# A change to a kernel

A Trainium2 kernel in raw Bass. Each change is traced through the code before it is run; then its result is given, and at the end why.

## The inputs

From the reference program:

~~~python
kernel_name = 'mk_gnn_resnorm_d1_gnn_r8_74b01e'
_drawn_inputs = setup_inputs
def setup_inputs(seed: int=0):
    np.random.seed(seed)
    _w = jnp.asarray
    def _rec_inputs():
        import jax
        import jax.numpy as jnp
        _gk = jax.random.key(seed)
        x = -8.776e-05 + 1 * jax.random.normal(jax.random.fold_in(_gk, 1), (6250, 256), jnp.float32)
        src = jax.random.randint(jax.random.fold_in(_gk, 2), (100000,), 0, 6250, jnp.int32)
        dst = jax.random.randint(jax.random.fold_in(_gk, 3), (100000,), 0, 6250, jnp.int32)
        _o = jnp.argsort(dst, stable=True)
        src = src[_o]
        dst = dst[_o]
        edge_type_16 = jax.random.randint(jax.random.fold_in(_gk, 12), (100000,), 0, 16, jnp.int32)
        edge_weight1 = jax.random.uniform(jax.random.fold_in(_gk, 13), (100000, 1), jnp.float32, 0.0, 0.999998)
        return (x, src, dst, edge_type_16, edge_weight1)
    x, src, dst, edge_type_16, edge_weight1 = _rec_inputs()
    def _L0_gnn_setup():
        import jax, jax.numpy as jnp
        import numpy as np
        N_NODES = 2500
        N_EDGES = 40000
        NUM_RELS = 16
        IN_FEAT = 256
        OUT_FEAT = 256
        key = jax.random.key(seed)
        k_h, k_w, k_n, k_s, k_d, k_r = jax.random.split(key, 6)
        h = jax.random.normal(k_h, (N_NODES, IN_FEAT), dtype=jnp.float32)
        weight = jax.random.normal(k_w, (NUM_RELS, IN_FEAT, OUT_FEAT), dtype=jnp.float32)
        norm = jax.random.uniform(k_n, (N_EDGES, 1), dtype=jnp.float32)
        src = jax.random.randint(k_s, (N_EDGES,), 0, N_NODES, dtype=jnp.int32)
        dst = jax.random.randint(k_d, (N_EDGES,), 0, N_NODES, dtype=jnp.int32)
        rel_type = jax.random.randint(k_r, (N_EDGES,), 0, NUM_RELS, dtype=jnp.int32)
        return {'h': h, 'weight': weight, 'norm': norm, 'src': src, 'dst': dst, 'rel_type': rel_type}
    _L0_gnn_all = _L0_gnn_setup()
    _L0_gnn_in = {k: v for k, v in _L0_gnn_all.items() if k in ('weight',)}
    del _L0_gnn_all
    return {'x': x, 'src': src, 'dst': dst, 'edge_type_16': edge_type_16, 'edge_weight1': edge_weight1, 'L0_gnn_weight': _L0_gnn_in['weight']}
def setup_inputs(seed=0):
    import zlib
    import numpy as np
    out = dict(_drawn_inputs(seed))
    spreads = {}
    factors = {}
    for name, (base, spread) in spreads.items():
        noise = np.random.default_rng([zlib.crc32(name.encode()), seed]).standard_normal(out[name].shape)
        drawn = base * np.exp(spread * noise) if base else spread * noise
        out[name] = jnp.asarray(drawn.astype(out[name].dtype))
    for name, factor in factors.items():
        out[name] = (out[name] * factor).astype(out[name].dtype)
    return out
~~~

## The kernel

This version passes the check below. Parts that the changes do not touch are left out, as marked.

~~~python
import concourse.bass as bass
from concourse import mybir
from contextlib import ExitStack
P = 128
EPS = 1e-5
BLOCK = 14
SEG = (3, 3, 4, 4)
def after(eng, sem, value):
    if not isinstance(value, int) or value > 0:
        eng.wait_ge(sem, value)
def resnorm_gnn(nc, x_cols, weight, src_lanes, rel_lanes, dst_lanes, norm_lanes,
                dst_blocks, out):
    f32, f32r, i32, bf16 = mybir.dt.float32, mybir.dt.float32r, mybir.dt.int32, mybir.dt.bfloat16
    ALU, ACT, AX = mybir.AluOpType, mybir.ActivationFunctionType, mybir.AxisListType
    NODES, F = out.shape
    RELS = 2 * weight.shape[0]
    TILES = x_cols.shape[1] // P
    HALVES = F // P
    PAIRS = RELS // 2
    STAGES = len(SEG)
    STAGE_RELS = RELS // STAGES
    STAGE_PAIRS = PAIRS // STAGES
    STAGE_ROWS = TILES * P * STAGE_RELS
    REL_BITS = STAGE_RELS.bit_length() - 1
    CHUNKS = src_lanes.shape[1]
    BLOCKS = CHUNKS // BLOCK
    SEG_START = [sum(SEG[:s]) for s in range(STAGES + 1)]
    GMAX = max(SEG)
    GROUPS = STAGES * BLOCKS
    RING = 4
    NAMED = 2 * RING
    ROUNDS = 7
    ROUND_GROUPS = BLOCKS // ROUNDS
    XRING = 4
    VALUES = 7
    BATCH_BLOCKS = 4
    SORT_BATCHES = BLOCKS // BATCH_BLOCKS
    VCOLS = VALUES * BLOCK
    SLICE = 8
    SCOLS = SLICE * STAGES * BLOCK
    BATCH = 4
    BATCHES = TILES // BATCH
    TROW = STAGE_RELS * F
    LAST = NODES - (TILES - 1) * P
    CONSTS = 10 + STAGES
    assert BLOCKS == ROUNDS * ROUND_GROUPS == SLICE * ROUNDS
    assert ROUND_GROUPS == NAMED
    assert TILES % (2 * BATCH) == 1 and RELS * TILES * P * P < 1 << 24 and SEG_START[-1] == BLOCK
    table = nc.dram_tensor("table", [STAGES * STAGE_ROWS, F], f32).ap()
    first_dram = nc.dram_tensor("first_dram", [BLOCKS, 1], i32).ap()
    further_dram = nc.dram_tensor("further_dram", [BLOCKS, 1], i32).ap()
    table_tiles = table.rearrange("(t p r) f -> t p (r f)", p=P, r=STAGE_RELS)
    xc = x_cols.rearrange("(h p) n -> p h n", p=P)
    PARTS = [(0, 3, 7), (0, 7, 4), (1, 1, 8),
             (1, 5, 8), (1, 1, 1), (2, 1, 7),
             (2, 5, 8), (2, 1, 2), (3, 1, 6),
             (3, 5, 8), (3, 1, 3)]
    STEPS = STAGES * TILES
    assert [sum(n * k for q, n, k in PARTS if q == s) for s in range(STAGES)] == [TILES] * STAGES
    PARTS.append((STAGES, 1, 1))
    LEAD = 2
    LOOP = [3, 6, 9]
    LAST_ROUND = [[(p, 0, u) for p in parts for u in range(PARTS[p][2])] for parts in ((4, 5), (7, 8), (10,))]
    def beside_groups(s, it):
        if not isinstance(it, int) or it < ROUNDS - 2:
            return [(LOOP[s], it, u) for u in range(PARTS[LOOP[s]][2])]
        return LAST_ROUND[s] if it == ROUNDS - 2 else []
    SLOT_START = [0] + [sum(n * k for _, n, k in PARTS[1:p]) % XRING for p in range(1, len(PARTS))]
    def slot(part, u):
        return (SLOT_START[part] + u) % XRING
    def slot_next(part, u):
        return (u + 1) % PARTS[0][2] % XRING if part == 0 else slot(part, u + 1)
    def slot_uses(part, b):
        return len(range((b - SLOT_START[part]) % XRING, PARTS[part][2], XRING))
    def step(part, it, u):
        b = slot(part, u)
        before = sum(n * k for _, n, k in PARTS[:part])
        used = sum(PARTS[p][1] * slot_uses(p, b) for p in range(part))
        return before + PARTS[part][2] * it + u, used + slot_uses(part, b) * it + u // XRING
    def advance(part, it, u, by):
        u += by
        while u >= PARTS[part][2]:
            u -= PARTS[part][2]
            if not isinstance(it, int) or it + 1 < PARTS[part][1]:
                it = it + 1
            elif part + 1 < len(PARTS):
                part, it = part + 1, 0
            else:
                return None
        return part, it, u
    STAGE_END_USES = [[sum(n * slot_uses(p, b) for p, (q, n, _) in enumerate(PARTS) if q <= s) for b in range(XRING)]
                      for s in range(STAGES)]
    ctx = ExitStack()
    with ctx:
        def sb(name, shape, dt):
            return ctx.enter_context(nc.sbuf_tensor(name, shape, dt))
        def sem(name):
            return ctx.enter_context(nc.semaphore(name))
# ... lines 99 to 103 left out
        w_raw = rows[:, :, :].rearrange("p (a s) (h n) -> p a (s h n)", a=4, h=2)
        W_RING = 4
# ... lines 106 to 110 left out
        PAD = RING * GMAX
# ... lines 112 to 124 left out
        first = sb("first", [1, GROUPS], i32)
# ... lines 126 to 143 left out
        def part(k, dt=f32, n=1):
            view = flat[:, k * CHUNKS:(k + n) * CHUNKS]
            return view if dt == f32 else view.bitcast(dt)
        src_i, rel_i, dst_i, norm_f = part(0, i32), part(1, i32), part(2, i32), part(3)
        key_i, low_i, srow_i, row_i, dlow_i, dhi_i, pack_i = (part(k, i32) for k in range(4, 11))
# ... lines 149 to 155 left out
        moved = part(4, n=VALUES).rearrange("p (b v c) -> p b v c", v=VALUES, c=BLOCK)
        high_f, packed_i, mlow_i, mdst_f, mnorm_f = part(11), part(12, i32), part(13, i32), part(14), part(15)
        dst_g = flat[0:BLOCKS, 13 * CHUNKS:13 * CHUNKS + BLOCK * P].bitcast(i32)
        hot = lane_hot[:, :, :, :].rearrange("p a n c -> p (a n c)")[:, 0:BLOCKS * STAGES * BLOCK].rearrange(
            "p (b q c) -> p b q c", q=STAGES, c=BLOCK)
        PIECE = TILES * P // (2 * ROUNDS)
        residual = [stage[:, b, 0:HALVES * PIECE].rearrange("p (h n) -> p h n", h=HALVES) for b in range(2)]
        stats = sb("stats", [P, 2, BATCH, 6], f32)
        mean_var = sb("mean_var", [P, 2, BATCH, 2], f32)
        std = sb("std", [P, 2, BATCH], f32)
        rstd = sb("rstd", [P, 2, BATCH], f32)
        shift = sb("shift", [P, 2, BATCH], f32)
        out_sb = rows[:, 0:2 * BATCH, :]
        psum = ctx.enter_context(nc.psum_tensor("psum", [P, 8, 2 * F], f32))
        bank = [psum[:, k, :] for k in range(8)]
        SUM_BANKS = 4
        w_in = [sem(f"w_in{k}") for k in range(W_RING)]
        x_in = [sem(f"x_in{b}") for b in range(XRING)]
        stored = [sem(f"stored{b}") for b in range(XRING)]
        gathered = [sem(f"gathered{b}") for b in range(RING * GMAX)]
        w_hi_done, w_lo_done = sem("w_hi_done"), sem("w_lo_done")
        x_hi_done, x_lo_done = sem("x_hi_done"), sem("x_lo_done")
        bank_done, evac_done = sem("bank_done"), sem("evac_done")
        edges_in, dst_g_in = sem("edges_in"), sem("dst_g_in")
        residual_in, residual_done = [sem("residual_in0"), sem("residual_in1")], sem("residual_done")
        made, consts, span_done, span_out, ranges_in = sem("made"), sem("consts"), sem("span_done"), sem("span_out"), sem("ranges_in")
        sort_steps = sem("sort_steps")
        hot_done, totals_done, late_done = sem("hot_done"), sem("totals_done"), sem("late_done")
        ranked_done = sem("ranked_done")
        slots_done, lanes_done = sem("slots_done"), sem("lanes_done")
        placed_done, permuted, moved_done, sorted_done = sem("placed_done"), sem("permuted"), sem("moved_done"), sem("sorted_done")
# ... lines 187 to 191 left out
        sum_first, sum_more = sem("sum_first"), sem("sum_more")
        all_added, acc_done, turned = sem("all_added"), sem("acc_done"), sem("turned")
        stats_done, aggr_done, std_done, rstd_done = sem("stats_done"), sem("aggr_done"), sem("std_done"), sem("rstd_done")
        shift_done, stats_seen = sem("shift_done"), sem("stats_seen")
        norm_dve, norm_act = sem("norm_dve"), sem("norm_act")
        out_done = [sem("out_done0"), sem("out_done1")]
        block = ctx.enter_context(nc.Block())
        def col(t, i, n=1):
            return t[:, bass.ds(i, n)]
        def chunk(s, beta, j=0):
            return BLOCKS * SEG_START[s] + SEG[s] * beta + j
        def gather_uses(s, u, it, j):
            per_round = ROUND_GROUPS // RING
            return sum(ROUNDS * per_round for n in SEG[:s] if n > j) + per_round * it + u // RING
        @block.sync
        def _(sp):
            def load_x(part, it, u):
                m, _ = step(part, it, u)
                b = slot(part, u)
                tile = m % TILES if isinstance(m, int) else m - PARTS[part][0] * TILES
                sp.dma_start(x_raw[:, b], xc[:, :, bass.ds(tile * P, P)]).then_inc(x_in[b], 16)
            def next_use(part, it, u):
                distance = XRING
                if part == 0 and u + XRING >= PARTS[0][2]:
                    distance = PARTS[0][2] - u + u % XRING
                return advance(part, it, u, distance)
            def run(part, it):
                for u in range(PARTS[part][2]):
                    m, _ = step(part, it, u)
                    after(sp, x_lo_done, m + 1)
                    use = next_use(part, it, u)
                    if use is not None:
                        load_x(*use)
                    after(sp, evac_done, STAGE_PAIRS * (m + 1))
                    sp.dma_start(table_tiles[bass.ds(m, 1)].rearrange("a p n -> (a p) n"),
                                 stage[:, slot(part, u)]).then_inc(stored[slot(part, u)], 16)
            def run_part(part):
                rounds = PARTS[part][1]
                if rounds > 1:
                    with sp.Fori(0, rounds - 1) as it:
                        run(part, it)
                run(part, rounds - 1)
            load_x(0, 0, 0)
            for k in range(PAIRS):
                if k >= W_RING:
                    sp.wait_ge(w_lo_done, k - W_RING + 1)
                sp.dma_start(w_raw[:, k % W_RING], weight[k]).then_inc(w_in[k % W_RING], 16)
                if 0 < k < XRING:
                    load_x(0, 0, k)
            run(0, 0)
            sp.wait_ge(span_done, 4)
            sp.dma_start(first_dram[:, :], span[:, 0:1]).then_inc(span_out, 16)
            sp.dma_start(further_dram[:, :], further_col[:, :]).then_inc(span_out, 16)
            sp.wait_ge(span_out, 32)
            sp.dma_start(first_all[:, :], first_dram.rearrange("g a -> a g").to_broadcast([P, BLOCKS])).then_inc(ranges_in, 16)
            for s in range(STAGES):
                sp.dma_start(first[:, s * BLOCKS:(s + 1) * BLOCKS], first_dram.rearrange("g a -> a g")).then_inc(ranges_in, 16)
                sp.dma_start(further[:, s * BLOCKS:(s + 1) * BLOCKS], further_dram.rearrange("g a -> a g")).then_inc(ranges_in, 16)
            run(0, 1)
            run(0, 2)
            run_part(1)
            for part in range(LEAD, len(PARTS) - 1):
                run_part(part)
            def load_residual(i, b):
                after(sp, residual_done, i - 1)
                sp.dma_start(residual[b], xc[:, :, bass.ds(i * PIECE, PIECE)]).then_inc(residual_in[b], 16)
            for b in range(XRING):
                sp.wait_ge(stored[b], 16 * STAGE_END_USES[STAGES - 1][b])
            load_residual(0, 0)
            load_residual(1, 1)
            with sp.Fori(1, ROUNDS) as it:
                load_residual(2 * it, 0)
                load_residual(2 * it + 1, 1)
            def store_out(q, b):
                sp.wait_ge(norm_dve, (BATCH // 2) * (q + 1))
                sp.wait_ge(norm_act, (BATCH // 2) * (q + 1))
                sp.dma_start(out[bass.ds(q * BATCH * P, BATCH * P), :].rearrange("(t p) f -> p t f", p=P),
                             out_sb[:, b * BATCH:(b + 1) * BATCH, :]).then_inc(out_done[b], 16)
            with sp.Fori(0, BATCHES // 2) as i:
                store_out(2 * i, 0)
                store_out(2 * i + 1, 1)
            sp.wait_ge(norm_dve, (BATCH // 2) * BATCHES + 1)
            sp.dma_start(out[(TILES - 1) * P:NODES, :], out_sb[0:LAST, 0, :]).then_inc(out_done[0], 16)
            sp.wait_ge(out_done[0], 16 * (BATCHES // 2 + 1))
            sp.wait_ge(out_done[1], 16 * (BATCHES // 2))
        @block.gpsimd
        def _(pool):
            pool.memset(ones_b[:, :], 1.0).then_inc(made, 1)
            pool.memset(later_b[:, :], -1.0).then_inc(made, 1)
            pool.memset(ident[:, :], 0.0).then_inc(made, 1)
            pool.wait_ge(made, 3)
            pool.affine_select(out=later_b[:, :], in_=later_b[:, :], compare_op=ALU.is_ge, fill=0.0, base=0,
                               pattern=[[-1, P]], channel_multiplier=1).then_inc(consts, 1)
            pool.affine_select(out=ident[:, :], in_=ident[:, :], compare_op=ALU.not_equal, fill=1.0, base=0,
                               pattern=[[-1, P]], channel_multiplier=1).then_inc(consts, 1)
            for s in range(STAGES):
                pool.memset(need[:, s:s + 1], float(SEG_START[s + 1] * P if s + 1 < STAGES else 0)).then_inc(consts, 1)
            pool.iota(slot_b[:, :], pattern=[[1, BLOCK]], base=0, channel_multiplier=0,
                      allow_small_or_imprecise_dtypes=True).then_inc(consts, 1)
# ... lines 291 to 300 left out
            def split_rest(m, b):
                pool.wait_ge(x_hi_done, m + 1)
                pool.tensor_tensor(x_split[:, b, 1], x_raw[:, b], x_split[:, b, 0].bitcast(f32),
                                   ALU.subtract).then_inc(x_lo_done, 1)
            split_rest(0, 0)
            for part in range(LEAD + 1):
                def run(it):
                    for u in range(PARTS[part][2]):
                        m, _ = step(part, it, u)
                        split_rest(m + 1, slot_next(part, u))
                if part == 1:
                    with pool.Fori(0, PARTS[1][1]) as it:
                        run(it)
                else:
                    for it in range(PARTS[part][1]):
                        run(it)
            def wait_tables(s):
                for b in range(XRING):
                    pool.wait_ge(stored[b], 16 * STAGE_END_USES[s][b])
            def gather(s, it, u, stages):
                beta = ROUND_GROUPS * it + u
                after(pool, lo_done, BLOCKS * s + beta - RING + 1)
                pool.wait_ge(row_now_done, BLOCKS * s + beta + 1)
                pool.sem_inc(pool_passed, 1)
                for j in range(SEG[s]):
                    k = (u % RING) * GMAX + j
                    pool.indirect_dma_start(
                        out=rows[:, k, :], out_offset=None, in_=table[0:stages * STAGE_ROWS, :],
                        in_offset=bass.IndirectOffsetOnAxis(ap=row_now[:, u * GMAX + j:u * GMAX + j + 1], axis=0),
                    ).then_inc(gathered[k], 16)
            pool.wait_ge(late_done, 1)
            is_late = pool.value_load(late[0:1, 0:1], min_val=0, max_val=1)
            def segment(s, stages):
                wait_tables(stages - 1)
                if s == 0:
                    for u in range(ROUND_GROUPS):
                        gather(s, 0, u, stages)
                with pool.Fori(1 if s == 0 else 0, ROUNDS) as it:
                    for u in range(ROUND_GROUPS):
                        gather(s, it, u, stages)
            with pool.If(is_late > 0):
                for s in range(STAGES - 1):
                    segment(s, STAGES)
            with pool.If(is_late < 1):
                for s in range(STAGES - 1):
                    segment(s, s + 1)
            segment(STAGES - 1, STAGES)
        @block.scalar
        def _(act):
            for dst_t, src_t in ((rel_i, rel_lanes), (src_i, src_lanes), (dst_i, dst_lanes), (norm_f, norm_lanes)):
                act.dma_start(dst_t, src_t[:, :]).then_inc(edges_in, 16)
            act.dma_start(dst_g, dst_blocks[:, :]).then_inc(dst_g_in, 16)
            def split_leading(m, b, used):
                act.wait_ge(x_in[b], 16 * (used + 1))
                after(act, bank_done, STAGE_PAIRS * (m - 2))
                nc.scalar.activation(x_split[:, b, 0], x_raw[:, b], ACT.Copy).then_inc(x_hi_done, 1)
            def transform(part, it, u):
                m, used = step(part, it, u)
                if PARTS[part][1] == 1 and u + 1 == PARTS[part][2]:
                    m_next, used_next = step(part + 1, 0, 0)
                elif u + 1 < PARTS[part][2]:
                    m_next, used_next = step(part, it, u + 1)
                else:
                    m_next, used_next = step(part, it + 1, 0)
                split_leading(m_next, slot_next(part, u), used_next)
                b = slot(part, u)
                after(act, stored[b], 16 * used)
                for k in range(STAGE_PAIRS):
                    act.wait_ge(bank_done, STAGE_PAIRS * m + k + 1)
                    nc.scalar.activation(stage[:, b, k * 2 * F:(k + 1) * 2 * F],
                                         bank[(b % 2) * STAGE_PAIRS + k], ACT.Copy).then_inc(evac_done, 1)
            split_leading(0, 0, 0)
            for k in range(PAIRS):
                act.wait_ge(w_in[k % W_RING], 16 * (k // W_RING + 1))
                nc.scalar.activation(w_split[:, 0, k].rearrange("p h n -> p (h n)"), w_raw[:, k % W_RING],
                                     ACT.Copy).then_inc(w_hi_done, 1)
            for it in range(PARTS[0][1]):
                for u in range(PARTS[0][2]):
                    transform(0, it, u)
            def keep_moved(q, b):
                act.wait_ge(permuted, BATCH_BLOCKS * (q + 1))
                nc.scalar.activation(moved[:, bass.ds(q * BATCH_BLOCKS, BATCH_BLOCKS)].rearrange("p b v c -> p (b v c)"),
                                     bank[SUM_BANKS + b][:, 0:BATCH_BLOCKS * VCOLS], ACT.Copy).then_inc(moved_done, 1)
            with act.Fori(0, 7) as it:
                for half in range(2):
                    transform(1, it, 2 * half)
                    transform(1, it, 2 * half + 1)
                    keep_moved(2 * it + half, half)
            def name_rows(c, r):
                act.copy(row_now[:, r * GMAX:(r + 1) * GMAX], col(row_s, c, GMAX)).then_inc(row_now_done, 1)
                act.copy(norm_now[:, r * GMAX:(r + 1) * GMAX], col(norm_s, c, GMAX)).then_inc(norm_now_done, 1)
                act.copy(off_now[:, r * GMAX:(r + 1) * GMAX], col(off_s, c, GMAX)).then_inc(off_now_done, 1)
            def scale(s, it, u):
                beta = ROUND_GROUPS * it + u
# ... lines 395 to 397 left out
                for j in range(SEG[s]):
                    k = (u % RING) * GMAX + j
                    act.wait_ge(gathered[k], 16 * (gather_uses(s, u, it, j) + 1))
                    nc.scalar.activation(msg[:, u % 2, 0, j, :], rows[:, k, :], ACT.Copy,
                                         scale=norm_now[:, u * GMAX + j:u * GMAX + j + 1]).then_inc(hi_done, 1)
                if isinstance(beta, int) and beta + RING >= BLOCKS and s + 1 < STAGES:
                    c = chunk(s + 1, beta + RING - BLOCKS)
                else:
                    c = chunk(s, beta + RING)
                name_rows(c, (u + RING) % NAMED)
# ... lines 408 to 415 left out
            def segment(s, beside):
                def run(it):
                    steps = beside_groups(s, it) if beside else []
                    for u in range(ROUND_GROUPS):
                        scale(s, it, u)
                        if u < len(steps):
                            transform(*steps[u])
                if s == 0:
                    run(0)
                with act.Fori(1 if s == 0 else 0, ROUNDS - 2) as it:
                    run(it)
                run(ROUNDS - 2)
                run(ROUNDS - 1)
            with act.If(is_late > 0):
                for part in range(LEAD + 1, len(PARTS) - 1):
                    if PARTS[part][1] > 1:
                        with act.Fori(0, PARTS[part][1]) as it:
                            for u in range(PARTS[part][2]):
                                transform(part, it, u)
                    else:
                        for u in range(PARTS[part][2]):
                            transform(part, 0, u)
                for s in range(STAGES - 1):
                    segment(s, False)
            with act.If(is_late < 1):
                for s in range(STAGES - 1):
                    segment(s, True)
            segment(STAGES - 1, False)
            def normalise(q, b, uses, tiles):
                act.wait_ge(aggr_done, q * BATCH + tiles)
                nc.scalar.activation(std[:, b, 0:tiles], mean_var[:, b, 0:tiles, 1], ACT.Sqrt,
                                     bias=eps[:, 0:1]).then_inc(std_done, 1)
                if tiles == 1:
                    return
                if uses is not None:
                    act.wait_ge(out_done[b], 16 * uses)
                act.wait_ge(shift_done, q + 1)
                for t in range(1, BATCH, 2):
                    nc.scalar.activation(out_sb[:, b * BATCH + t, :], bank[b * BATCH + t][:, 0:F], ACT.Identity,
                                         bias=shift[:, b, t:t + 1], scale=rstd[:, b, t:t + 1]).then_inc(norm_act, 1)
            normalise(0, 0, None, BATCH)
            normalise(1, 1, None, BATCH)
            with act.Fori(1, BATCHES // 2) as i:
                normalise(2 * i, 0, i, BATCH)
                normalise(2 * i + 1, 1, i, BATCH)
            normalise(BATCHES, 0, BATCHES // 2, 1)
        @block.vector
        def _(dve):
            chain = [0]
            def link(instruction):
                chain[0] += 1
                instruction.then_inc(sort_steps, 1)
                dve.wait_ge(sort_steps, chain[0])
            def next_rest(part, it, u):
                m, _ = step(part, it, u)
                b = slot_next(part, u)
                dve.wait_ge(x_hi_done, m + 2)
                nc.vector.tensor_tensor(x_split[:, b, 1], x_raw[:, b], x_split[:, b, 0].bitcast(f32),
                                        ALU.subtract).then_inc(x_lo_done, 1)
            for k in range(PAIRS):
                dve.wait_ge(w_hi_done, k + 1)
                nc.vector.tensor_tensor(w_split[:, 1, k].rearrange("p h n -> p (h n)"), w_raw[:, k % W_RING],
                                        w_split[:, 0, k].rearrange("p h n -> p (h n)").bitcast(f32),
                                        ALU.subtract).then_inc(w_lo_done, 1)
            def blocks(t):
                return t.rearrange("p (b c) -> p b c", c=BLOCK)
            V = nc.vector
            dve.wait_ge(edges_in, 16 * 4)
            dve.wait_ge(w_lo_done, PAIRS)
            dve.wait_ge(consts, CONSTS)
            link(V.memset(goes_on, 1.0))
# ... lines 487 to 491 left out
            dve.wait_ge(dst_g_in, 16)
            V.tensor_reduce(span[:, 0:1], dst_g, AX.X, ALU.min).then_inc(span_done, 1)
            V.tensor_reduce(span[:, 1:2], dst_g, AX.X, ALU.max).then_inc(span_done, 1)
            dve.wait_ge(span_done, 2)
# ... lines 496 to 565 left out
                def seg(t):
                    return t.rearrange("p (b c) -> p b c", c=BLOCK)[:, :, SEG_START[s]:SEG_START[s + 1]]
                def summing(t):
                    return t[:, BLOCKS * SEG_START[s]:BLOCKS * SEG_START[s + 1]].rearrange("p (b c) -> p b c", c=SEG[s])
# ... lines 570 to 591 left out
            def lane_is(offsets, b, n, opened):
                V.tensor_tensor(onehot[:, b, 0:n, :],
                                lane[:, :].rearrange("p (a n) -> p a n", a=1).to_broadcast([P, n, P]),
                                offsets.rearrange("p (g a) -> p g a", a=1).to_broadcast([P, n, P]),
                                ALU.is_equal).then_inc(opened, 1)
            def add_window(node, b):
                place = acc[:, :, bass.ds(node, P)]
                V.tensor_tensor(place, place, psum[:, SUM_BANKS + HALVES * b:SUM_BANKS + HALVES * (b + 1), 0:P],
                                ALU.add).then_inc(acc_done, 1)
            def open_group(g, slot, n):
                dve.wait_ge(off_now_done, g + 1)
                lane_is(off_now[:, slot * GMAX:slot * GMAX + n], slot % 2, n, onehot_first)
            def split_group(s, it, u):
                beta = ROUND_GROUPS * it + u
                for j in range(SEG[s]):
                    dve.wait_ge(hi_done, chunk(s, beta, j + 1))
                    k = (u % RING) * GMAX + j
                    split = V.scalar_tensor_tensor(out=msg[:, u % 2, 1, j, :], in0=rows[:, k, :],
                                                   scalar=norm_now[:, u * GMAX + j:u * GMAX + j + 1],
                                                   in1=msg[:, u % 2, 0, j, :].bitcast(f32),
                                                   op0=ALU.mult, op1=ALU.subtract)
                split.then_inc(lo_done, 1)
            def find_group(g):
                node = dve.value_load(first[0:1, bass.ds(g, 1)], min_val=0, max_val=NODES - 1)
                windows = dve.value_load(further[0:1, bass.ds(g, 1)], min_val=0, max_val=TILES - 1)
                return node, windows, dve.snap(more) + g
# ... lines 618 to 634 left out
            def add_residual(it, b, u):
                g = BLOCKS * (STAGES - 1) + ROUND_GROUPS * it + u
                added = dve.snap(more) + g
                dve.wait_ge(residual_in[b], 16 * (it + 1))
                dve.wait_ge(acc_done, added)
                place = acc[:, :, bass.ds((2 * it + b) * PIECE, PIECE)]
                V.tensor_tensor(place, place, residual[b], ALU.add).then_inc(residual_done, 1)
                dve.wait_ge(residual_done, 2 * it + b + 1)
            def group(s, it, u):
                g = BLOCKS * s + ROUND_GROUPS * it + u
                begins = isinstance(g, int) and g == 0
                if not begins:
                    place = find_group(g - 1)
                split_group(s, it, u)
                if not begins:
                    finish_group(g - 1, (u - 1) % NAMED, *place)
                n = max(SEG[s], SEG[min(s + 1, STAGES - 1)]) if u == ROUND_GROUPS - 1 else SEG[s]
                open_group(g + 1, (u + 1) % NAMED, n)
            dve.wait_ge(x_lo_done, step(LEAD + 1, 0, 0)[0] + 1)
            is_late = dve.value_load(late[0:1, 0:1], min_val=0, max_val=1)
            open_group(0, 0, SEG[0])
            def segment(s, beside):
                def run(it):
                    steps = beside_groups(s, it) if beside else []
                    for u in range(ROUND_GROUPS):
                        group(s, it, u)
                        if u < len(steps):
                            next_rest(*steps[u])
                        if s == STAGES - 1 and u in (3, 7):
                            add_residual(it, u // 4, u)
                if s == 0:
                    run(0)
                with dve.Fori(1 if s == 0 else 0, ROUNDS - 2) as it:
                    run(it)
                run(ROUNDS - 2)
                run(ROUNDS - 1)
            with dve.If(is_late > 0):
                for part in range(LEAD + 1, len(PARTS) - 1):
                    if PARTS[part][1] > 1:
                        with dve.Fori(0, PARTS[part][1]) as it:
                            for u in range(PARTS[part][2]):
                                next_rest(part, it, u)
                    else:
                        for u in range(PARTS[part][2]):
                            next_rest(part, 0, u)
                for s in range(STAGES - 1):
                    segment(s, False)
            with dve.If(is_late < 1):
                for s in range(STAGES - 1):
                    segment(s, True)
            segment(STAGES - 1, False)
            finish_group(GROUPS - 1, NAMED - 1, *find_group(GROUPS - 1))
            dve.wait_ge(acc_done, dve.snap(more) + GROUPS)
            dve.sem_inc(all_added, 1)
            def normalise(q, b, uses, tiles):
                for t in range(tiles):
                    dve.wait_ge(turned, q * BATCH + t + 1)
                    nc.vector.bn_stats(stats[:, b, t, :], bank[b * BATCH + t][:, 0:F]).then_inc(stats_done, 1)
                dve.wait_ge(stats_done, q * BATCH + tiles)
                dve.sem_inc(stats_seen, 1)
                for t in range(tiles):
                    nc.vector.bn_aggr(mean_var[:, b, t, :], stats[:, b, t, :]).then_inc(aggr_done, 1)
                dve.wait_ge(std_done, q + 1)
                nc.vector.reciprocal(rstd[:, b, 0:tiles], std[:, b, 0:tiles]).then_inc(rstd_done, 1)
                dve.wait_ge(rstd_done, q + 1)
                nc.vector.scalar_tensor_tensor(out=shift[:, b, 0:tiles], in0=mean_var[:, b, 0:tiles, 0], scalar=-1.0,
                                               in1=rstd[:, b, 0:tiles], op0=ALU.mult, op1=ALU.mult).then_inc(shift_done, 1)
                if uses is not None:
                    dve.wait_ge(out_done[b], 16 * uses)
                for t in range(0, tiles, 2):
                    nc.vector.tensor_scalar(out_sb[:, b * BATCH + t, :], bank[b * BATCH + t][:, 0:F],
                                            mean_var[:, b, t, 0:1], rstd[:, b, t:t + 1],
                                            ALU.subtract, ALU.mult).then_inc(norm_dve, 1)
            normalise(0, 0, None, BATCH)
            normalise(1, 1, None, BATCH)
            with dve.Fori(1, BATCHES // 2) as i:
                normalise(2 * i, 0, i, BATCH)
                normalise(2 * i + 1, 1, i, BATCH)
            normalise(BATCHES, 0, BATCHES // 2, 1)
        @block.tensor
        def _(pe):
            PRODUCTS = ((0, 0), (0, 1), (1, 0))
            def transform(part, it, u):
                s, b = PARTS[part][0], slot(part, u)
                m, _ = step(part, it, u)
                pe.wait_ge(x_lo_done, m + 1)
                back = 1 if u == 0 and part <= 1 and isinstance(it, int) else 2
                for k in range(STAGE_PAIRS):
                    pair = STAGE_PAIRS * s + k
                    if part == 0 and it == 0 or (u == 0 and k == 0):
                        pe.wait_ge(w_lo_done, pair + 1)
                    after(pe, evac_done, STAGE_PAIRS * (m - back) + k + 1)
                    steps = [(a, c, h) for a, c in PRODUCTS for h in range(HALVES)]
                    for n, (a, c, h) in enumerate(steps):
                        last = nc.tensor.matmul(bank[(b % 2) * STAGE_PAIRS + k], x_split[:, b, a, h],
                                                w_split[:, c, pair, h], start=n == 0, stop=n == len(steps) - 1)
                    last.then_inc(bank_done, 1)
            for u in range(PARTS[0][2]):
                transform(0, 0, u)
            pe.wait_ge(hot_done, STAGES)
            for i in range(BLOCKS // SLICE):
                b = SUM_BANKS + 2 * (i % 2)
                after(pe, ranked_done, i - 1)
                slice_hot = hot[:, i * SLICE:(i + 1) * SLICE].rearrange("p b q c -> p (b q c)")
                nc.tensor.matmul(bank[b][:, 0:SCOLS], ones_b[:, :], slice_hot, start=True, stop=True)
                nc.tensor.matmul(bank[b + 1][:, 0:SCOLS], later_b[:, :], slice_hot,
                                 start=True, stop=True).then_inc(totals_done, 1)
                if i < PARTS[0][2]:
# ... lines 743 to 745 left out
            def permute(q, b, which):
                if which[0] == 0:
                    after(pe, moved_done, q - 1)
                for e in which:
                    pe.wait_ge(placed_done, BATCH_BLOCKS * q + e + 1)
                    for c in range(BLOCK):
                        last = nc.tensor.matmul(bank[SUM_BANKS + b][:, e * VCOLS:(e + 1) * VCOLS],
                                                lane_hot[:, e % 2, :, c],
                                                placed[:, e % 2, :, :, c].rearrange("p v s -> p (v s)"),
                                                start=c == 0, stop=c == BLOCK - 1, skip_group_check=True)
                    last.then_inc(permuted, 1)
            def sort_round(it):
                for half in range(2):
                    permute(2 * it + half, half, (0, 1))
                    transform(1, it, 2 * half)
                    permute(2 * it + half, half, (2, 3))
                    transform(1, it, 2 * half + 1)
# ... lines 763 to 768 left out
            pe.reg_mov(more, 0)
            def sum_group(b, n, done):
                for j in range(n):
                    for h in range(HALVES):
                        for a in range(2):
                            last = nc.tensor.matmul(psum[:, SUM_BANKS + HALVES * b + h, 0:P],
                                                    msg[:, b, a, j, h * P:(h + 1) * P],
                                                    onehot[:, b, j, :], start=j == 0 and a == 0,
                                                    stop=j == n - 1 and a == 1)
                last.then_inc(done, 1)
            def group(s, it, u):
                g = BLOCKS * s + ROUND_GROUPS * it + u
                windows = pe.value_load(further[0:1, bass.ds(g, 1)], min_val=0, max_val=TILES - 1)
                pe.wait_ge(lo_done, g + 1)
                sum_group(u % 2, SEG[s], sum_first)
                with pe.If(windows > 0):
                    with pe.Fori(1, windows + 1):
                        pe.reg_add(more, more, 1)
                        pe.wait_ge(onehot_more, pe.snap(more))
                        sum_group(u % 2, SEG[s], sum_more)
            pe.wait_ge(moved_done, SORT_BATCHES)
            pe.wait_ge(ranges_in, 16 * (1 + 2 * STAGES))
            pe.wait_ge(late_done, 1)
            is_late = pe.value_load(late[0:1, 0:1], min_val=0, max_val=1)
            def segment(s, beside):
                def run(it):
                    steps = beside_groups(s, it) if beside else []
                    for u in range(ROUND_GROUPS):
                        if u < len(steps):
                            transform(*steps[u])
                        group(s, it, u)
                with pe.Fori(0, ROUNDS - 2) as it:
                    run(it)
                run(ROUNDS - 2)
                run(ROUNDS - 1)
            with pe.If(is_late > 0):
                for part in range(LEAD + 1, len(PARTS) - 1):
                    if PARTS[part][1] > 1:
                        with pe.Fori(0, PARTS[part][1]) as it:
                            for u in range(PARTS[part][2]):
                                transform(part, it, u)
                    else:
                        for u in range(PARTS[part][2]):
                            transform(part, 0, u)
                for s in range(STAGES - 1):
                    segment(s, False)
            with pe.If(is_late < 1):
                for s in range(STAGES - 1):
                    segment(s, True)
            segment(STAGES - 1, False)
            def turn(q, b, tiles, first):
                for t in range(tiles):
                    if not first:
                        pe.wait_ge(norm_act if t % 2 else norm_dve, (BATCH // 2) * (q - 2) + t // 2 + 1)
                    for h in range(HALVES):
                        last = nc.tensor.transpose(bank[b * BATCH + t][:, h * P:(h + 1) * P],
                                                   acc[:, h, bass.ds((q * BATCH + t) * P, P)], ident[:, :])
                    last.then_inc(turned, 1)
            pe.wait_ge(consts, CONSTS)
            pe.wait_ge(all_added, 1)
            for q in range(BATCHES):
                turn(q, q % 2, BATCH, q < 2)
            turn(BATCHES, 0, 1, False)
def kernel(x, src, dst, edge_type_16, edge_weight1, L0_gnn_weight):
    import numpy as np
    import concourse.bacc as bacc
    from concourse.bass_utils import run_bass_kernel_spmd
    x, w = np.asarray(x), np.asarray(L0_gnn_weight)
    nodes, feats = x.shape
    rels = w.shape[0]
    edges = np.asarray(src).shape[0]
    tiles = -(-nodes // P)
    chunks = -(-edges // (P * BLOCK)) * BLOCK
    x_rows = np.concatenate([x, np.zeros((tiles * P - nodes, feats), x.dtype)])
    def padded(a, fill):
        a = np.asarray(a).reshape(-1)
        return np.concatenate([a, np.full(chunks * P - edges, fill, a.dtype)])
    def lanes(a):
        return np.ascontiguousarray(a.reshape(chunks, P).T)
    dst_flat = padded(dst, nodes - 1)
    arrays = {
        "x_cols": np.ascontiguousarray(x_rows.T),
        "weight": np.ascontiguousarray(w.reshape(rels // 2, 2, feats // P, P, feats).transpose(0, 3, 2, 1, 4))
                    .reshape(rels // 2, P, -1),
        "src_lanes": lanes(padded(src, 0)),
# ... lines 854 to 859 left out
    args = [nc.dram_tensor(n, a.shape, mybir.dt.from_np(a.dtype), kind="ExternalInput").ap()
            for n, a in arrays.items()]
    out = nc.dram_tensor("out", (nodes, feats), mybir.dt.float32, kind="ExternalOutput").ap()
# ... lines 863 to 866 left out
~~~

## The check

Each version is built for the chip and then run in the instruction-level simulator with its race detector on. The run must end, and the outputs must be finite and agree with the reference within bounds. A version can fail by a data race, a semaphore race, a deadlock, NaN or inf, wrong values, a read of memory that it has not written, or a refusal by the build. The simulator fills memory that was never written with NaN and refuses most reads of bytes that still belong to an earlier tile.

## Change 1, to the kernel above

~~~diff
--- before.py
+++ after.py
@@ -38,7 +38,9 @@
     VCOLS = VALUES * BLOCK
     SLICE = 8
     SCOLS = SLICE * STAGES * BLOCK
-    BATCH = 4
+    BATCH = 8
+    BY_VECTOR = (0, 1)
+    BY_SCALAR = tuple(t for t in range(BATCH) if t not in BY_VECTOR)
     BATCHES = TILES // BATCH
     TROW = STAGE_RELS * F
     LAST = NODES - (TILES - 1) * P
@@ -168,6 +170,9 @@
         out_sb = rows[:, 0:2 * BATCH, :]
         psum = ctx.enter_context(nc.psum_tensor("psum", [P, 8, 2 * F], f32))
         bank = [psum[:, k, :] for k in range(8)]
+        def turned_tile(b, t):
+            n = b * BATCH + t
+            return bank[n // 2][:, n % 2 * F:(n % 2 + 1) * F]
         SUM_BANKS = 4
         w_in = [sem(f"w_in{k}") for k in range(W_RING)]
         x_in = [sem(f"x_in{b}") for b in range(XRING)]
@@ -215,8 +220,10 @@
                 if part == 0 and u + XRING >= PARTS[0][2]:
                     distance = PARTS[0][2] - u + u % XRING
                 return advance(part, it, u, distance)
-            def run(part, it):
+            def run(part, it, weights=PAIRS):
                 for u in range(PARTS[part][2]):
+                    if weights + u < PAIRS:
+                        load_weight(weights + u)
                     m, _ = step(part, it, u)
                     after(sp, x_lo_done, m + 1)
                     use = next_use(part, it, u)
@@ -231,14 +238,16 @@
                     with sp.Fori(0, rounds - 1) as it:
                         run(part, it)
                 run(part, rounds - 1)
+            def load_weight(k):
+                after(sp, w_lo_done, k - W_RING + 1)
+                sp.dma_start(w_raw[:, k % W_RING], weight[k]).then_inc(w_in[k % W_RING], 16)
             load_x(0, 0, 0)
-            for k in range(PAIRS):
-                if k >= W_RING:
-                    sp.wait_ge(w_lo_done, k - W_RING + 1)
-                sp.dma_start(w_raw[:, k % W_RING], weight[k]).then_inc(w_in[k % W_RING], 16)
-                if 0 < k < XRING:
+            for k in range(W_RING):
+                load_weight(k)
+                if k > 0:
                     load_x(0, 0, k)
-            run(0, 0)
+            run(0, 0, W_RING)
+            run(0, 1)
             sp.wait_ge(span_done, 4)
             sp.dma_start(first_dram[:, :], span[:, 0:1]).then_inc(span_out, 16)
             sp.dma_start(further_dram[:, :], further_col[:, :]).then_inc(span_out, 16)
@@ -247,7 +256,6 @@
             for s in range(STAGES):
                 sp.dma_start(first[:, s * BLOCKS:(s + 1) * BLOCKS], first_dram.rearrange("g a -> a g")).then_inc(ranges_in, 16)
                 sp.dma_start(further[:, s * BLOCKS:(s + 1) * BLOCKS], further_dram.rearrange("g a -> a g")).then_inc(ranges_in, 16)
-            run(0, 1)
             run(0, 2)
             run_part(1)
             for part in range(LEAD, len(PARTS) - 1):
@@ -263,14 +271,13 @@
                 load_residual(2 * it, 0)
                 load_residual(2 * it + 1, 1)
             def store_out(q, b):
-                sp.wait_ge(norm_dve, (BATCH // 2) * (q + 1))
-                sp.wait_ge(norm_act, (BATCH // 2) * (q + 1))
-                sp.dma_start(out[bass.ds(q * BATCH * P, BATCH * P), :].rearrange("(t p) f -> p t f", p=P),
+                sp.wait_ge(norm_dve, len(BY_VECTOR) * (q + 1))
+                sp.wait_ge(norm_act, len(BY_SCALAR) * (q + 1))
+                sp.dma_start(out[q * BATCH * P:(q + 1) * BATCH * P, :].rearrange("(t p) f -> p t f", p=P),
                              out_sb[:, b * BATCH:(b + 1) * BATCH, :]).then_inc(out_done[b], 16)
-            with sp.Fori(0, BATCHES // 2) as i:
-                store_out(2 * i, 0)
-                store_out(2 * i + 1, 1)
-            sp.wait_ge(norm_dve, (BATCH // 2) * BATCHES + 1)
+            for q in range(BATCHES):
+                store_out(q, q % 2)
+            sp.wait_ge(norm_dve, len(BY_VECTOR) * BATCHES + 1)
             sp.dma_start(out[(TILES - 1) * P:NODES, :], out_sb[0:LAST, 0, :]).then_inc(out_done[0], 16)
             sp.wait_ge(out_done[0], 16 * (BATCHES // 2 + 1))
             sp.wait_ge(out_done[1], 16 * (BATCHES // 2))
@@ -369,13 +376,17 @@
                     act.wait_ge(bank_done, STAGE_PAIRS * m + k + 1)
                     nc.scalar.activation(stage[:, b, k * 2 * F:(k + 1) * 2 * F],
                                          bank[(b % 2) * STAGE_PAIRS + k], ACT.Copy).then_inc(evac_done, 1)
-            split_leading(0, 0, 0)
-            for k in range(PAIRS):
+            def split_weight(k):
                 act.wait_ge(w_in[k % W_RING], 16 * (k // W_RING + 1))
                 nc.scalar.activation(w_split[:, 0, k].rearrange("p h n -> p (h n)"), w_raw[:, k % W_RING],
                                      ACT.Copy).then_inc(w_hi_done, 1)
+            split_leading(0, 0, 0)
+            for k in range(STAGE_PAIRS):
+                split_weight(k)
             for it in range(PARTS[0][1]):
                 for u in range(PARTS[0][2]):
+                    if it == 0 and STAGE_PAIRS + u < PAIRS:
+                        split_weight(STAGE_PAIRS + u)
                     transform(0, it, u)
             def keep_moved(q, b):
                 act.wait_ge(permuted, BATCH_BLOCKS * (q + 1))
@@ -450,8 +461,8 @@
                 if uses is not None:
                     act.wait_ge(out_done[b], 16 * uses)
                 act.wait_ge(shift_done, q + 1)
-                for t in range(1, BATCH, 2):
-                    nc.scalar.activation(out_sb[:, b * BATCH + t, :], bank[b * BATCH + t][:, 0:F], ACT.Identity,
+                for t in BY_SCALAR:
+                    nc.scalar.activation(out_sb[:, b * BATCH + t, :], turned_tile(b, t), ACT.Identity,
                                          bias=shift[:, b, t:t + 1], scale=rstd[:, b, t:t + 1]).then_inc(norm_act, 1)
             normalise(0, 0, None, BATCH)
             normalise(1, 1, None, BATCH)
@@ -688,8 +699,9 @@
             dve.sem_inc(all_added, 1)
             def normalise(q, b, uses, tiles):
                 for t in range(tiles):
-                    dve.wait_ge(turned, q * BATCH + t + 1)
-                    nc.vector.bn_stats(stats[:, b, t, :], bank[b * BATCH + t][:, 0:F]).then_inc(stats_done, 1)
+                    if t % 2 == 0:
+                        dve.wait_ge(turned, q * BATCH + min(t + 2, tiles))
+                    nc.vector.bn_stats(stats[:, b, t, :], turned_tile(b, t)).then_inc(stats_done, 1)
                 dve.wait_ge(stats_done, q * BATCH + tiles)
                 dve.sem_inc(stats_seen, 1)
                 for t in range(tiles):
@@ -701,8 +713,8 @@
                                                in1=rstd[:, b, 0:tiles], op0=ALU.mult, op1=ALU.mult).then_inc(shift_done, 1)
                 if uses is not None:
                     dve.wait_ge(out_done[b], 16 * uses)
-                for t in range(0, tiles, 2):
-                    nc.vector.tensor_scalar(out_sb[:, b * BATCH + t, :], bank[b * BATCH + t][:, 0:F],
+                for t in BY_VECTOR[:tiles]:
+                    nc.vector.tensor_scalar(out_sb[:, b * BATCH + t, :], turned_tile(b, t),
                                             mean_var[:, b, t, 0:1], rstd[:, b, t:t + 1],
                                             ALU.subtract, ALU.mult).then_inc(norm_dve, 1)
             normalise(0, 0, None, BATCH)
@@ -818,10 +830,11 @@
             segment(STAGES - 1, False)
             def turn(q, b, tiles, first):
                 for t in range(tiles):
-                    if not first:
-                        pe.wait_ge(norm_act if t % 2 else norm_dve, (BATCH // 2) * (q - 2) + t // 2 + 1)
+                    if not first and t % 2 == 0:
+                        done, share = (norm_dve, BY_VECTOR) if t in BY_VECTOR else (norm_act, BY_SCALAR)
+                        pe.wait_ge(done, len(share) * (q - 2) + share.index(t + 1) + 1)
                     for h in range(HALVES):
-                        last = nc.tensor.transpose(bank[b * BATCH + t][:, h * P:(h + 1) * P],
+                        last = nc.tensor.transpose(turned_tile(b, t)[:, h * P:(h + 1) * P],
                                                    acc[:, h, bass.ds((q * BATCH + t) * P, P)], ident[:, :])
                     last.then_inc(turned, 1)
             pe.wait_ge(consts, CONSTS)
~~~

### Trace

1. Hunks in order.
- Constants: `BATCH` 4→8, new `BY_VECTOR=(0,1)`, `BY_SCALAR=(2..7)`. This resizes stats, mean_var, std, rstd, shift and `out_sb`.
- `turned_tile(b, t)`: two 256-column tiles per PSUM bank.
- SP `run` gains `weights`; `load_weight` is split out; weights 4..7 are loaded inside `run(0, 0, W_RING)` (w_in, w_lo_done, w_raw).
- `run(0, 1)` moves ahead of `span_done`, the two DRAM stores and the `ranges_in` loads.
- `store_out`: Python loop over q, new thresholds on norm_dve and norm_act.
- ACT: `split_weight` for k=2..7 moves into the first transforms; `normalise` uses `BY_SCALAR`.
- DVE: `turned` is waited in pairs; `BY_VECTOR` tiles are normalised.
- PE: `turn` waits on even t only and writes `turned_tile`.

2. Constants. NODES=6250 gives TILES=49, LAST=106, BATCHES=6. The assert term `TILES % (2 * BATCH) == 1` is 49%16=1. `out_sb = rows[:, 0:16, :]`: is rows that long? `w_raw` views rows as a=4 pieces of s·256 elements, and weight[k] holds 2·2·256=1024 per partition, so s=4 and rows has 16 slots. It fits exactly. The five statistics tensors grow from 352 to 704 bytes per partition, which is small; the total cannot be formed from the printed lines.

3. Slots 8..15 of rows are newly written by the output. Does a gather or scale still use them? ACT has executed every `act.wait_ge(gathered[k], ...)`, and its reads raise hi_done, which DVE waits on in `split_group`. DVE's reads raise lo_done, which PE waits on before the last sums. PE turns only after `all_added`, DVE waits on `turned`, and ACT waits on `aggr_done`. Every earlier access precedes the first output write.

4. Weight start on SP. k=0..3: `after(sp, w_lo_done, k - 3)` has values at most 0, so there is no wait; x 1..3 load between. `run(0,0,4)`: u=0 loads weight 4 after w_lo_done≥1, u=1 weight 5 after ≥2, u=2 weight 6 after ≥3, u=3 weight 7 after ≥4; u=4 gives 8<8, false. Other runs default to 8, so they never load.

5. Can this hang? ACT does `split_leading(0,0,0)`, weights 0 and 1, then u=0: weight 2 and transform 0, which needs bank_done 1 and 2. PE needs x_lo_done 1 (Pool) and w_lo_done 1, 2, which DVE supplies from weights 0 and 1. So evac_done reaches 2, and SP leaves its u=0.
ACT u=1 takes weight 3 (already loaded) and transform 1. ACT u=2 needs weight 4, loaded at SP u=0 before SP's evac wait. ACT u=3 needs weight 5, loaded at SP u=1, after evac_done 2. ACT u=4 needs weight 6, at SP u=2 after evac_done 4. ACT u=5 needs weight 7, at SP u=3, after evac_done 6 and w_lo_done 4; the latter comes from weight 3, split at ACT u=1. Each need is met by an earlier trip, so there is no cycle.

6. w_raw overwrite: weight 4 goes into slot 0 after w_lo_done 1. DVE raised that after its own read of w_raw[0] and after w_hi_done 1, ACT's read. w_in[0] goes 16→32 only after ACT had passed its wait at 16. One increment in flight per semaphore.

7. Does PE read a weight too early now that weights 2..7 are late? Stage 0 uses pairs 0 and 1, with waits 1 and 2 at it=0. Stage 1's first tile waits only for pair 2 (value 3) at k=0, while k=1 reads pair 3. That is covered elsewhere: PE passes `pe.wait_ge(hot_done, STAGES)` before leaving it=0, and DVE makes hot only after `dve.wait_ge(w_lo_done, PAIRS)`. DVE needs only weight 7 from ACT u=5, and PE's seven `transform(0, 0, u)` do not need hot.

8. Moved `run(0, 1)`. SP now waits for evac_done up to 28 (m=13) before it publishes ranges. PE runs totals i with `after(pe, ranked_done, i - 1)`; the body under `if i < PARTS[0][2]` is left out, and its bound of seven matches the transforms of it=1. Does anything before those need ranges_in? The printed PE wait on it comes after `moved_done, SORT_BATCHES`. The DVE consumers of `first_all` lie in left-out lines. Printed DVE code makes span directly after the dst_g wait, and hot and ranking are per-relation counts, not node offsets. A wait on ranges_in before ranking finished could close a cycle; no printed line shows one. In the opposite direction, SP's `span_done, 4` needs only DVE, which has passed those steps by then. ranges_in still totals 16·9, as PE expects. `span` and `further_col` are read later by the DMA than before; any overwrite of them would be in unseen lines.

9. x traffic in the moved run: tile (0,2,0) takes slot 0 and is loaded at SP's (0,1,4) after x_lo_done 12, before ACT's look-ahead at (0,1,6). It needs nothing from the range stores.

10. PSUM layout of the tail: b=0 is tiles 0..15 → banks 0..3, b=1 banks 4..7. Two transposes per tile, two tiles per bank. Could a later transpose spoil an earlier tile? The Trainium skill's PSUM page says `first_mm` clears bits over the bank, not data, and that packed transposes are fine since nothing accumulates. Data of the first tile survives.

11. Bank collisions among engines. PE against DVE: bn_stats for even t waits `q * 8 + t + 2`, so both tiles of the bank are in. PE refill at t=0 waits norm_dve ≥ 2(q-2)+2; at t=2 norm_act ≥ 6(q-2)+2; t=4 +4; t=6 +6. Each covers both tiles of the bank. ACT against DVE: DVE normalises tiles 0, 1 (bank 0 or 4), ACT tiles 2..7 (banks 1..3 or 5..7), so they never share a bank. ACT begins only after `shift_done, q + 1`, behind all bn_stats of q; DVE's next statistics are in the other four banks. The split (0,1) rather than odd/even is what keeps the engines apart.

12. Small buffers at q+2: rstd and shift are rewritten after DVE saw all eight turned of q+2, whose t=6 waited for all six norm_act of q. std is rewritten by ACT after it waited shift_done for q, so the reciprocal had finished. The four intermediate same-engine waits (stats_done, aggr through std_done, rstd_done) scale with BATCH.

13. Counts at the end. Last tile: turn(6,0,1) waits norm_dve 2·4+2=10, exactly the total after q=4 (5·2). DVE waits turned 48+min(2,1)=49, stats_done 49; ACT aggr_done 49; std_done 7. It rewrites only column 0, which ACT's tiles 2..7 do not read. out_done[0]≥48 from q=0,2,4. `BY_VECTOR[:1]` adds one: 13, matching SP's 2·6+1. The final waits are 64 and 48, matching four and three stores. Loop `Fori(1, 3)` covers q=2..5 with uses 1, 2. Stored rows 0..6143, then 6144..6249.

14. Tail progress: SP store q waits 2(q+1) and 6(q+1); ACT and DVE for q+2 wait out_done of q; PE for q+2 waits norms of q. Each points backward.

15. Forecast. Riskiest access: DVE and ACT reading two-tile banks, closed by `BY_VECTOR = (0, 1)` with the pairwise `turned` wait. The remaining doubt is the later publication of ranges_in against unseen DVE waits. No fault follows from printed lines; a pass is expected.

Verdict before the run: it passes the check (chance of passing: 83 in 100).

### Result

The version passed the check.

## Why change 1 passed

A near version failed with a data race:

~~~text
PsumBankConflict: PSUM bank conflict (core 0): DVE READ(psum) and the earlier PE WRITE(psum) both use PSUM bank 0, partitions 0-31, and nothing orders them: the earlier instruction is PE instruction #6290 and engine DVE is only synchronized with PE instructions through #6288.
Prior Instruction I-35743 :  PE Matmult out=[dt.float32@psum_set+384:[[4096, 128], [1, 128]]] in=[dt.float32@ident_set:[[128, 128], [1, 128]], dt.float32@acc_set+6528:[[12800, 128], [1, 128]]] start_tensor_calc=True stop_tensor_calc=True is_transpose=True tile_size=(128, 128) tile_position=(0, 0)  update:S[turned]++1
[cut]
~~~

From that version to this one (the hunks that bear on the fault; 3 others are left out):

~~~diff
--- before.py
+++ after.py
@@ -40,5 +40,5 @@
     SCOLS = SLICE * STAGES * BLOCK
     BATCH = 8
-    BY_VECTOR = (0, 4)
+    BY_VECTOR = (0, 1)
     BY_SCALAR = tuple(t for t in range(BATCH) if t not in BY_VECTOR)
     BATCHES = TILES // BATCH
@@ -701,5 +700,6 @@
             def normalise(q, b, uses, tiles):
                 for t in range(tiles):
-                    dve.wait_ge(turned, q * BATCH + t + 1)
+                    if t % 2 == 0:
+                        dve.wait_ge(turned, q * BATCH + min(t + 2, tiles))
                     nc.vector.bn_stats(stats[:, b, t, :], turned_tile(b, t)).then_inc(stats_done, 1)
                 dve.wait_ge(stats_done, q * BATCH + tiles)
@@ -831,7 +831,7 @@
             def turn(q, b, tiles, first):
                 for t in range(tiles):
-                    if not first:
+                    if not first and t % 2 == 0:
                         done, share = (norm_dve, BY_VECTOR) if t in BY_VECTOR else (norm_act, BY_SCALAR)
-                        pe.wait_ge(done, len(share) * (q - 2) + share.index(t) + 1)
+                        pe.wait_ge(done, len(share) * (q - 2) + share.index(t + 1) + 1)
                     for h in range(HALVES):
                         last = nc.tensor.transpose(turned_tile(b, t)[:, h * P:(h + 1) * P],
~~~

The easiest place to break was packing two turned tiles into one PSUM bank with `bank[n // 2][:, n % 2 * F:(n % 2 + 1) * F]`. Tile 1's transposes write bank 0, where DVE's `bn_stats` reads tile 0. Disjoint columns do not help. The message's rule is that a DVE read and a PE write on one bank and partitions must be ordered, and the Trainium skill's PSUM page also counts collisions per bank and quadrant, not per address.

The near version waited `q * BATCH + t + 1`, so tile 0's statistics started after one `turned`. Its message fits: the write at psum+384 is 256+128, the second half of tile 1, reading acc at 6528 = 6400+128. PE #6290 is that transpose, and DVE was synchronized only through #6288, likely tile 0's second transpose. The printed part of the message names no DVE instruction, but the only printed DVE read of bank 0 that follows just one `turned` is `bn_stats` of tile 0.

This version waits `q * BATCH + min(t + 2, tiles)` on even `t`, so both tiles of a bank are finished before either is read. On refill, `share.index(t + 1) + 1` makes PE wait for both tiles' normalisation. In the normalisation, `BY_VECTOR = (0, 1)` leaves DVE bank 0 or 4 and ACT the other three of each half. Those last two protections were not isolated by a run: not run.

The trace in hindsight. Step 11 decided it, with the pairwise `turned` wait.

Step 10 is false in "b=0 is tiles 0..15": b=0 holds tiles 0..7 in banks 0..3, and b=1 holds tiles 8..15 in banks 4..7.

Step 12 is false in "four intermediate same-engine waits" that "scale with BATCH". The `stats_done` and `aggr_done` waits scale with BATCH, while `std_done` and `rstd_done` wait `q + 1`. `aggr_done` is raised by DVE and waited by ACT, and `std_done` is raised by ACT and waited by DVE, so neither is a same-engine wait.

Step 8 is false in "per-relation counts": `hot` is shaped with `q=STAGES`, and a stage covers four relations. Step 8 also rested on left-out DVE lines for the later `ranges_in` and for what ranking reads, and step 7 on left-out lines for where hot is made. The simulator pass settles these doubts for this build and these inputs, not for a chip.

To carry over. When a change packs two tiles into the same quadrants of one PSUM bank, recheck every wait that ordered one tile: reader and refill must be ordered against both tiles of the bank, and engines that share tiles must be divided by bank or quadrant, or ordered, as by a wait.
